# A change to a kernel

A Trainium2 kernel in Tile for eight cores. Each change is traced through the code before it is run; then its result is given, and at the end why.

## The reference

~~~python
import numpy as np
import jax
import jax.numpy as jnp
def _softmax(x, axis=-1):
    return jax.nn.softmax(x, axis=axis)
def _gelu(x):
    return jax.nn.gelu(x, approximate=True)
def _silu(x):
    return jax.nn.silu(x)
def _sigmoid(x):
    return jax.nn.sigmoid(x)
def _layernorm(x, axis=-1, eps=1e-05):
    m = jnp.mean(x, axis=axis, keepdims=True)
    v = jnp.var(x, axis=axis, keepdims=True)
    return (x - m) / jnp.sqrt(v + eps)
def _scatter_add(tgt, idx, src, axis=0):
    return tgt.at[idx].add(src)
def _segment_sum(src, seg, n):
    return jax.ops.segment_sum(src, seg, n)
kernel_name = 'mk_seq_postln_d1_jaxref_r8_19f16a'
def setup_float32(seed: int=0):
    np.random.seed(seed)
    _w = jnp.asarray
    def _L0_attn_setup():
        import jax, jax.numpy as jnp
        import numpy as np
        EMBED_DIM = 128
        key = jax.random.key(0)
        ks = jax.random.split(key, 9)
        B, S, D = (4, 512, EMBED_DIM)
        s = 1.0 / np.sqrt(D)
        inp = {'x': jax.random.normal(ks[0], (B, S, D), dtype=jnp.float32)}
        names = ['q', 'k', 'v', 'out']
        for i, n in enumerate(names):
            inp[f'w_{n}'] = jax.random.uniform(ks[1 + 2 * i], (D, D), jnp.float32, -s, s)
            inp[f'b_{n}'] = jax.random.uniform(ks[2 + 2 * i], (D,), jnp.float32, -s, s)
        return inp
    _L0_attn_in = _L0_attn_setup()
    def _L0_ffn_setup():
        import jax, jax.numpy as jnp
        import numpy as np
        IN_DIM = 128
        HIDDEN = 128
        OUT_DIM = 128
        NUM_EXPERTS = 16
        TOP_K = 2
        ROUTER_TEMP = 1.0
        LN_EPS = 1e-05
        def _layernorm(h, g, b):
            mu = jnp.mean(h, axis=-1, keepdims=True)
            var = jnp.mean(jnp.square(h - mu), axis=-1, keepdims=True)
            return (h - mu) * jax.lax.rsqrt(var + LN_EPS) * g + b
        key = jax.random.key(0)
        ks = jax.random.split(key, 8)
        s_in = 1.0 / np.sqrt(IN_DIM)
        s_h = 1.0 / np.sqrt(HIDDEN)
        x = jax.random.normal(ks[0], (4, 256, IN_DIM), dtype=jnp.float32)
        Wr = jax.random.uniform(ks[1], (IN_DIM, NUM_EXPERTS), jnp.float32, -s_in, s_in)
        br = jax.random.uniform(ks[2], (NUM_EXPERTS,), jnp.float32, -s_in, s_in)
        W1 = jax.random.uniform(ks[3], (NUM_EXPERTS, IN_DIM, HIDDEN), jnp.float32, -s_in, s_in)
        b1 = jax.random.uniform(ks[4], (NUM_EXPERTS, HIDDEN), jnp.float32, -s_in, s_in)
        g1 = jnp.ones((NUM_EXPERTS, HIDDEN), jnp.float32)
        be1 = jnp.zeros((NUM_EXPERTS, HIDDEN), jnp.float32)
        W2 = jax.random.uniform(ks[5], (NUM_EXPERTS, HIDDEN, OUT_DIM), jnp.float32, -s_h, s_h)
        b2 = jax.random.uniform(ks[6], (NUM_EXPERTS, OUT_DIM), jnp.float32, -s_h, s_h)
        return {'x': x, 'Wr': Wr, 'br': br, 'W1': W1, 'b1': b1, 'g1': g1, 'be1': be1, 'W2': W2, 'b2': b2}
    _L0_ffn_in = _L0_ffn_setup()
    _d = {'L0_attn_x': _L0_attn_in['x'], 'L0_attn_w_q': _L0_attn_in['w_q'], 'L0_attn_b_q': _L0_attn_in['b_q'], 'L0_attn_w_k': _L0_attn_in['w_k'], 'L0_attn_b_k': _L0_attn_in['b_k'], 'L0_attn_w_v': _L0_attn_in['w_v'], 'L0_attn_b_v': _L0_attn_in['b_v'], 'L0_attn_w_out': _L0_attn_in['w_out'], 'L0_attn_b_out': _L0_attn_in['b_out'], 'L0_ffn_Wr': _L0_ffn_in['Wr'], 'L0_ffn_br': _L0_ffn_in['br'], 'L0_ffn_W1': _L0_ffn_in['W1'], 'L0_ffn_b1': _L0_ffn_in['b1'], 'L0_ffn_g1': _L0_ffn_in['g1'], 'L0_ffn_be1': _L0_ffn_in['be1'], 'L0_ffn_W2': _L0_ffn_in['W2'], 'L0_ffn_b2': _L0_ffn_in['b2']}
    _x0 = _d['L0_attn_x']
    _d['L0_attn_x'] = jax.random.normal(jax.random.fold_in(jax.random.key(0), 1), (8, 1024, 128), dtype=_x0.dtype)
    del _x0
    return _d
def reference_float32(L0_attn_x, L0_attn_w_q, L0_attn_b_q, L0_attn_w_k, L0_attn_b_k, L0_attn_w_v, L0_attn_b_v, L0_attn_w_out, L0_attn_b_out, L0_ffn_Wr, L0_ffn_br, L0_ffn_W1, L0_ffn_b1, L0_ffn_g1, L0_ffn_be1, L0_ffn_W2, L0_ffn_b2):
    def _L0_attn_ref(x, w_q, b_q, w_k, b_k, w_v, b_v, w_out, b_out):
        import jax, jax.numpy as jnp
        import numpy as np
        EMBED_DIM = 128
        D = x.shape[-1]
        scaling = 1.0 / jnp.sqrt(jnp.asarray(D, x.dtype))
        q = jnp.einsum('bsd,ed->bse', x, w_q) + b_q
        k = jnp.einsum('bsd,ed->bse', x, w_k) + b_k
        v = jnp.einsum('bsd,ed->bse', x, w_v) + b_v
        scores = jnp.einsum('bqd,bkd->bqk', q, k) * scaling
        attn = jax.nn.softmax(scores, axis=-1)
        out = jnp.einsum('bqk,bkd->bqd', attn, v)
        return jnp.einsum('bsd,ed->bse', out, w_out) + b_out
    def _L0_ffn_ref(x, Wr, br, W1, b1, g1, be1, W2, b2):
        import jax, jax.numpy as jnp
        import numpy as np
        IN_DIM = 128
        HIDDEN = 128
        OUT_DIM = 128
        NUM_EXPERTS = 16
        TOP_K = 2
        ROUTER_TEMP = 1.0
        LN_EPS = 1e-05
        def _layernorm(h, g, b):
            mu = jnp.mean(h, axis=-1, keepdims=True)
            var = jnp.mean(jnp.square(h - mu), axis=-1, keepdims=True)
            return (h - mu) * jax.lax.rsqrt(var + LN_EPS) * g + b
        orig_shape = x.shape[:-1]
        x_flat = x.reshape(-1, x.shape[-1])
        logits = (x_flat @ Wr + br) / max(ROUTER_TEMP, 1e-06)
        probs = jax.nn.softmax(logits, axis=-1)
        topk_w, topk_idx = jax.lax.top_k(probs, TOP_K)
        topk_w = topk_w / jnp.clip(jnp.sum(topk_w, axis=-1, keepdims=True), 1e-09)
        h = jnp.einsum('nc,ech->neh', x_flat, W1) + b1
        h = _layernorm(h, g1, be1)
        h = jax.nn.gelu(h, approximate=False)
        expert_out = jnp.einsum('neh,eho->neo', h, W2) + b2
        sel = jnp.take_along_axis(expert_out, topk_idx[:, :, None], axis=1)
        y_flat = jnp.sum(sel * topk_w[:, :, None], axis=1)
        return y_flat.reshape(*orig_shape, y_flat.shape[-1])
    x = L0_attn_x
    x = _layernorm(x + _L0_attn_ref(x, L0_attn_w_q, L0_attn_b_q, L0_attn_w_k, L0_attn_b_k, L0_attn_w_v, L0_attn_b_v, L0_attn_w_out, L0_attn_b_out), axis=-1)
    x = _layernorm(x + _L0_ffn_ref(x, L0_ffn_Wr, L0_ffn_br, L0_ffn_W1, L0_ffn_b1, L0_ffn_g1, L0_ffn_be1, L0_ffn_W2, L0_ffn_b2), axis=-1)
    return x
_drawn_inputs = setup_float32
def setup_float32(seed=0):
    import zlib
    import numpy as np
    out = dict(_drawn_inputs(seed))
    spreads = {'L0_ffn_g1': (1.0, 0.2), 'L0_ffn_be1': (0.0, 0.292)}
    factors = {'L0_attn_b_q': 21.397, 'L0_attn_b_k': 64.0}
    for name, (base, spread) in spreads.items():
        noise = np.random.default_rng([zlib.crc32(name.encode()), seed]).standard_normal(out[name].shape)
        drawn = base * np.exp(spread * noise) if base else spread * noise
        out[name] = jnp.asarray(drawn.astype(out[name].dtype))
    for name, factor in factors.items():
        out[name] = (out[name] * factor).astype(out[name].dtype)
    return out
def setup_inputs():
    return {k: jnp.asarray(v).astype(jnp.bfloat16) for k, v in setup_float32(0).items()}
def reference(**inputs):
    out = reference_float32(**{k: v.astype(jnp.float32) for k, v in inputs.items()})
    return jax.tree.map(lambda v: v.astype(jnp.bfloat16), out)
~~~

## The kernel

This version passes the check below.

~~~python
import concourse.tile as tile
import concourse.bass as bass
from concourse import mybir
dt = mybir.dt
AF = mybir.ActivationFunctionType
ALU = mybir.AluOpType
AX = mybir.AxisListType
BF = dt.bfloat16
F32 = dt.float32
I32 = dt.int32
ISQ = 1.0 / (128.0 ** 0.5)
BETA = 0.25
def input_shard_spec():
    return {"L0_attn_x": (("core_a", "core_b", "hbm"), None, None)}
def kernel(tc, ins, outs):
    nc = tc.nc
    V, S, G, T = nc.vector, nc.scalar, nc.gpsimd, nc.tensor
    out = outs[0]
    PS = bass.MemoryType.PSUM
    with (
        tc.tile_pool(name="c", bufs=1) as c,
        tc.tile_pool(name="w", bufs=6) as wk,
        tc.tile_pool(name="ck", bufs=6) as ck,
        tc.tile_pool(name="s", bufs=6) as sm,
        tc.tile_pool(name="pq", bufs=5, space=PS) as pq,
        tc.tile_pool(name="ph", bufs=3, space=PS) as ph,
    ):
        ET = mybir.EngineType
        with tc.manual_schedule(engines={ET.PE, ET.Activation, ET.DVE, ET.Pool}):
            zero = c.tile([128, 512], BF, name="zero")
            V.memset(zero[:], 0.0)
            fb = ph.tile([128, 512], F32, name="h")
            for _ in range(8):
                T.matmul(fb[:], zero[:, 0:128], zero[:], start=True, stop=True)
            xb = c.tile([128, 8, 128], BF, name="xb")
            nc.sync.dma_start(out=xb[:], in_=ins["L0_attn_x"][0].rearrange("(p t) c -> p t c", t=8))
            wl = {}
            for n, e in (("k", S), ("q", S), ("v", nc.sync), ("out", S)):
                wl[n] = c.tile([128, 128], BF, name="w" + n)
                e.dma_start(out=wl[n][:], in_=ins["L0_attn_w_" + n][:, :])
            bq = c.tile([128, 1], BF, name="bq")
            nc.sync.dma_start(out=bq[:], in_=ins["L0_attn_b_q"][:].unsqueeze(1))
            wr = c.tile([128, 16], BF, name="wr")
            nc.sync.dma_start(out=wr[:], in_=ins["L0_ffn_Wr"][:, :])
            w1 = c.tile([128, 16, 128], BF, name="w1")
            nc.sync.dma_start(out=w1[:], in_=ins["L0_ffn_W1"][:].rearrange("e c h -> c e h"))
            bv = c.tile([128, 1], BF, name="bv")
            nc.sync.dma_start(out=bv[:], in_=ins["L0_attn_b_v"][:].unsqueeze(1))
            boc = c.tile([128, 1], BF, name="boc")
            nc.sync.dma_start(out=boc[:], in_=ins["L0_attn_b_out"][:].unsqueeze(1))
            w2 = c.tile([128, 16, 128], BF, name="w2")
            nc.sync.dma_start(out=w2[:], in_=ins["L0_ffn_W2"][:].rearrange("e h o -> h e o"))
            b1 = c.tile([16, 128], BF, name="b1")
            nc.sync.dma_start(out=b1[:], in_=ins["L0_ffn_b1"][:, :])
            be = c.tile([16, 128], BF, name="be")
            nc.sync.dma_start(out=be[:], in_=ins["L0_ffn_be1"][:, :])
            b2 = c.tile([16, 128], BF, name="b2")
            nc.sync.dma_start(out=b2[:], in_=ins["L0_ffn_b2"][:, :])
            brb = c.tile([128, 16], BF, name="brb")
            nc.sync.dma_start(out=brb[:], in_=ins["L0_ffn_br"][:].partition_broadcast(128))
            gb = c.tile([128, 8, 128], BF, name="gb")
            gv = ins["L0_ffn_g1"][:].rearrange("(j two) h -> two j h", two=2)
            nc.sync.dma_start(out=gb[0:64], in_=gv[0].partition_broadcast(64))
            nc.sync.dma_start(out=gb[64:128], in_=gv[1].partition_broadcast(64))
            ir = c.tile([128, 128], dt.int16, name="ir")
            G.iota(ir[:], pattern=[[1, 128]], base=0, channel_multiplier=0)
            ipi = c.tile([128, 1], dt.int16, name="ipi")
            G.iota(ipi[:], pattern=[[0, 1]], base=0, channel_multiplier=1)
            ip = c.tile([128, 1], F32, name="ip")
            V.tensor_copy(ip[:], ipi[:])
            idn = c.tile([128, 128], BF, name="idn")
            V.tensor_scalar(idn[:], ir[:], ip[:], None, ALU.is_equal)
            Gc = c.tile([128, 144], BF, name="Gc")
            V.tensor_scalar(Gc[:, 0:128], idn[:], -1.0 / 128, None, ALU.add)
            cen = Gc[:, 0:128]
            tri = c.tile([128, 128], BF, name="tri")
            V.tensor_scalar(tri[:], ir[:], ip[:], None, ALU.is_ge)
            iA = c.tile([128, 40], BF, name="iA")
            V.tensor_scalar(iA[:], ir[:, 0:40], 1.0, None, ALU.add)
            iB = c.tile([128, 40], BF, name="iB")
            V.tensor_scalar(iB[:], ir[:, 0:40], -1.0, 40.0, ALU.mult, ALU.add)
            b1s = c.tile([1, 128], BF, name="b1s")
            V.memset(b1s[:], 1.0 / (128 * BETA))
            nbeta = c.tile([128, 1], F32, name="nbeta")
            V.memset(nbeta[:], -BETA)
            Mall = c.tile([128, 8, 16], BF, name="Mall")
            one = c.tile([128, 128], BF, name="one")
            G.memset(one[:], 1.0)
            n40 = c.tile([128, 1], F32, name="n40")
            n24 = c.tile([128, 128], BF, name="n24")
            G.memset(n24[:], -24.0 / 128)
            xs2 = c.tile([128, 9], F32, name="xs2")
            uz = c.tile([128, 9], BF, name="uz")
            z4 = c.tile([128, 1], F32, name="z4")
            safe = c.tile([128, 1], F32, name="safe")
            fl = c.tile([128, 1], F32, name="fl")
            fi = c.tile([128, 1], I32, name="fi")
            evf = c.tile([128, 8, 1], F32, name="evf")
            D = []
            for i in range(8):
                d = c.tile([128, 16, 64], BF, name=f"D{i}")
                dw = c.tile([128, 16, 64], BF, name=f"DW{i}")
                D.append((d, dw))
            def rsq_steps(v, n, E, y, scale=1.0 / 128):
                t = sm.tile([128, n], F32, name="rst")
                u = sm.tile([128, n], F32, name="rsu")
                st = [
                    lambda: E.tensor_scalar(u[:], v, scale, 1e-5, ALU.mult, ALU.add),
                    lambda: E.tensor_scalar(y.bitcast(I32), u[:].bitcast(I32), -0.5, float(0x5F3759DF), ALU.mult, ALU.add),
                ]
                for _ in range(2):
                    st.append(lambda: E.tensor_tensor(t[:], y, y, ALU.mult))
                    if E is V:
                        st.append(lambda: E.scalar_tensor_tensor(t[:], t[:], -0.5, u[:], ALU.mult, ALU.mult))
                        st.append(lambda: E.scalar_tensor_tensor(y, t[:], 1.5, y, ALU.add, ALU.mult))
                    else:
                        st.append(lambda: E.tensor_tensor(t[:], t[:], u[:], ALU.mult))
                        st.append(lambda: E.tensor_scalar(t[:], t[:], -0.5, 1.5, ALU.mult, ALU.add))
                        st.append(lambda: E.tensor_tensor(y, t[:], y, ALU.mult))
                return st
            def weave(*lists):
                for k in range(max(len(x) for x in lists)):
                    for x in lists:
                        if k < len(x):
                            x[k]()
            def fill(ps, n):
                for _ in range(n):
                    T.matmul(ps, zero[:, 0:128], zero[:, 0:ps.shape[-1]], start=True, stop=True, skip_group_check=True)
            for i in range(8):
                dw = D[i][1]
                G.memset(dw[:, :, 40:64] if i % 2 == 0 else dw[:, :, 0:24], 0.0)
            ind = c.tile([16, 16, 64], BF, name="ind")
            V.tensor_copy(ind[:], idn[0:16, 0:16].unsqueeze(2).to_broadcast([16, 16, 64]))
            indf = ind[:].rearrange("p a b -> p (a b)")
            Va = c.tile([128, 8, 145], BF, name="Va")
            G.memset(Va[:, :, 144:145], 1.0)
            p0 = pq.tile([128, 512], F32, name="q")
            T.matmul(p0[:, 0:128], wl["q"][:], wl["k"][:], start=True, stop=True)
            T.matmul(p0[:, 128:129], wl["k"][:], bq[:], start=True, stop=True)
            T.matmul(p0[0:1, 256:384], bq[:], wl["k"][:], start=True, stop=True)
            Mb = c.tile([128, 128], BF, name="Mb")
            S.mul(Mb[:], p0[:, 0:128], ISQ)
            cr = c.tile([1, 128], BF, name="cr")
            S.mul(cr[:], p0[0:1, 256:384], ISQ / 8)
            cq = c.tile([128, 1], F32, name="cq")
            S.mul(cq[:], p0[:, 128:129], ISQ)
            jg = c.tile([128, 8, 128], BF, name="jg")
            V.tensor_tensor(jg[:], xb[:], xb[:], ALU.mult)
            V.tensor_reduce(xs2[:, 0:8], jg[:], AX.X, ALU.add)
            G.tensor_scalar(xs2[:, 0:8], xs2[:, 0:8], 64.0, 12800.0, ALU.add, ALU.min)
            G.tensor_scalar(xs2[:, 0:8], xs2[:, 0:8], 1.0 / 128, None, ALU.mult)
            for k in range(4):
                o = uz if k == 3 else xs2
                G.tensor_tensor(o[:, 0:8], xs2[:, 0:8], xs2[:, 0:8], ALU.mult)
            xTp = pq.tile([128, 8, 128], BF, name="q")
            for t in range(8):
                T.transpose(xTp[:, t], xb[:, t], idn[:])
            T.matmul(p0[:, 384:512], Mb[:], Mb[:], start=True, stop=False)
            T.matmul(p0[:, 384:512], cr[:], cr[:], start=False, stop=True)
            S.activation(p0[:, 0:128], p0[:, 384:512], AF.Square, accum_out=xs2[:, 8:9])
            S.activation(xs2[:, 8:9], xs2[:, 8:9], AF.Square)
            S.activation(uz[:, 8:9], xs2[:, 8:9], AF.Square)
            xT = c.tile([128, 8, 128], BF, name="xT")
            V.tensor_copy(xT[:, 0:4], xTp[:, 0:4])
            V.tensor_copy(xT[:, 4:8], xTp[:, 4:8])
            xTf = xT[:].rearrange("p a b -> p (a b)")
            qT = c.tile([128, 1024], BF, name="qT")
            for i in range(2):
                qp = pq.tile([128, 512], F32, name="q")
                T.matmul(qp[:], Mb[:], xTf[:, i * 512:(i + 1) * 512], start=True, stop=True)
                if i == 0:
                    S.activation(qT[:, 0:512], qp[:], AF.Identity, bias=cq[:])
                    kp = ph.tile([128, 512], F32, name="h")
                    for t in range(8):
                        T.matmul(kp[:, 0:1], one[:], uz[:, t:t + 1], start=(t == 0), stop=(t == 7))
                    T.matmul(kp[:, 1:2], one[:], uz[:, 8:9], start=True, stop=True)
                    V.tensor_scalar(z4[:], kp[:, 1:2], 1e-35, None, ALU.add)
                    V.tensor_scalar(safe[:], kp[:, 0:1], z4[:], (80.0 / 128) ** 16 / 128 ** 3, ALU.mult, ALU.is_le)
                else:
                    V.tensor_scalar(qT[:, 512:1024], qp[:], cq[:], None, ALU.add)
            PT = c.tile([128, 8, 1024], BF, name="PT")
            scn = [0]
            def scores(n):
                for _ in range(n):
                    k = scn[0]
                    scn[0] += 1
                    h, kb = k // 8, k % 8
                    sp = ph.tile([128, 512], F32, name="h")
                    T.matmul(sp[:], xT[:, kb], qT[:, h * 512:(h + 1) * 512], start=True, stop=True)
                    S.activation(PT[:, kb, h * 512:(h + 1) * 512], sp[:], AF.Exp, scale=safe[:])
            w1c = c.tile([128, 16, 128], BF, name="w1c")
            wm1 = c.tile([128, 16], F32, name="wm1")
            f1 = c.tile([128, 16, 64], F32, name="wf1")
            f2 = c.tile([128, 16, 32], F32, name="wf2")
            f3 = c.tile([128, 16, 16], F32, name="wf3")
            def w1_sums():
                G.tensor_tensor(f1[:], w1[:, :, 0:64], w1[:, :, 64:128], ALU.add)
                G.tensor_tensor(f2[:], f1[:, :, 0:32], f1[:, :, 32:64], ALU.add)
                G.tensor_tensor(f3[:], f2[:, :, 0:16], f2[:, :, 16:32], ALU.add)
                V.tensor_reduce(wm1[:], f3[:], AX.X, ALU.add)
                bm = c.tile([16, 1], F32, name="bm1")
                bc = c.tile([16, 128], BF, name="b1c")
                V.tensor_reduce(bm[:], b1[:], AX.X, ALU.add)
                V.tensor_scalar(bm[:], bm[:], 1.0 / 128, None, ALU.mult)
                V.tensor_scalar(bc[:], b1[:], bm[:], None, ALU.subtract)
                nc.sync.dma_start(out=b1r[:], in_=bc[:])
                G.tensor_scalar(wm1[:], wm1[:], 1.0 / 128, None, ALU.mult)
                for k in range(4):
                    ks = slice(4 * k, 4 * k + 4)
                    G.tensor_tensor(w1h[:, ks], w1[:, ks], wm1[:, ks].unsqueeze(2).to_broadcast([128, 4, 128]), ALU.subtract)
            w1h = c.tile([128, 16, 128], BF, name="w1h")
            b1r = c.tile([1, 16, 128], BF, name="b1r")
            def centre_w1(k):
                ks = slice(4 * k, 4 * k + 4)
                wp = pq.tile([128, 4, 128], F32, name="q")
                T.matmul(wp[:], cen, w1h[:, ks], start=True, stop=False)
                T.matmul(wp[:], b1s[:], b1r[:, ks], start=False, stop=True)
                S.copy(w1c[:, ks], wp[:])
            scores(3)
            p1 = pq.tile([128, 512], F32, name="q")
            T.matmul(p1[:, 0:16], cen, wr[:], start=True, stop=True)
            V.tensor_copy(Gc[:, 128:144], p1[:, 0:16])
            wrl = c.tile([128, 16], BF, name="wrl")
            V.tensor_tensor(wrl[:], p1[:, 0:16], Gc[:, 128:144], ALU.subtract)
            scores(1)
            p2 = pq.tile([128, 512], F32, name="q")
            T.matmul(p2[:, 0:144], wl["out"][:], Gc[:], start=True, stop=True)
            wo2 = c.tile([128, 144], BF, name="wo2")
            V.tensor_copy(wo2[:], p2[:, 0:144])
            scores(1)
            p3 = pq.tile([128, 512], F32, name="q")
            T.matmul(p3[:, 0:144], wl["v"][:], wo2[:], start=True, stop=True)
            T.matmul(p3[:, 144:288], bv[:].to_broadcast([128, 128]), wo2[:], start=True, stop=False)
            T.matmul(p3[:, 144:288], boc[:].to_broadcast([128, 128]), Gc[:], start=False, stop=True)
            Ua = c.tile([128, 144], BF, name="Ua")
            V.tensor_copy(Ua[:], p3[:, 0:144])
            bo = c.tile([128, 144], F32, name="bo")
            V.tensor_copy(bo[:], p3[:, 144:288])
            scores(1)
            for h in range(3):
                n = (3, 3, 2)[h]
                vp = pq.tile([128, 512], F32, name="q")
                for i in range(n):
                    T.matmul(vp[:, i * 144:(i + 1) * 144], xT[:, 3 * h + i], Ua[:], start=True, stop=True)
                V.tensor_tensor(Va[:, 3 * h:3 * h + n, 0:144], vp[:, 0:n * 144].rearrange("p (a b) -> p a b", b=144),
                                bo[:].unsqueeze(1).to_broadcast([128, n, 144]), ALU.add)
                scores(1)
            xc = c.tile([128, 8, 144], F32, name="xc")
            for h in range(3):
                n = (3, 3, 2)[h]
                rp = pq.tile([128, 512], F32, name="q")
                for i in range(n):
                    T.matmul(rp[:, i * 144:(i + 1) * 144], xT[:, 3 * h + i], Gc[:], start=True, stop=True)
                    T.matmul(rp[:, i * 144 + 128:(i + 1) * 144], xT[:, 3 * h + i], wrl[:], start=False, stop=True,
                             skip_group_check=True)
                V.tensor_copy(xc[:, 3 * h:3 * h + n], rp[:, 0:n * 144].rearrange("p (a b) -> p a b", b=144))
                if h:
                    scores(1)
            w1_sums()
            br = c.tile([128, 16], F32, name="br")
            V.scalar_tensor_tensor(br[:], ir[:, 0:16], -1e-6, brb[:], ALU.mult, ALU.add)
            x1 = c.tile([128, 8, 128], BF, name="x1")
            R = [dict() for _ in range(4)]
            A = [dict() for _ in range(2)]
            def av_tile(h, i, sc=False):
                if i == 0:
                    A[h]["za"] = wk.tile([128, 4, 144], F32, name="za", bufs=2)
                    A[h]["ri"] = sm.tile([128, 4], F32, name="ri")
                    A[h]["vs"] = sm.tile([128, 4], F32, name="vs")
                if i % 2 == 0:
                    A[h]["av"] = pq.tile([128, 512], F32, name="q")
                za, ri, vs, av = A[h]["za"], A[h]["ri"], A[h]["vs"], A[h]["av"]
                t = 4 * h + i
                o = (i % 2) * 145
                for kb in range(8):
                    T.matmul(av[:, o:o + 145], PT[:, kb, t * 128:(t + 1) * 128], Va[:, kb], start=(kb == 0), stop=(kb == 7))
                    if kb == 3 and sc:
                        scores(1)
                if sc:
                    scores(1)
                A[h][i] = av
            def av_z(h, i):
                za, ri, vs, av = A[h]["za"], A[h]["ri"], A[h]["vs"], A[h][i]
                t = 4 * h + i
                o = (i % 2) * 145
                jk = wk.tile([128, 128], BF, name="jv")
                return [
                    lambda: V.reciprocal(ri[:, i:i + 1], av[:, o + 144:o + 145]),
                    lambda: V.scalar_tensor_tensor(za[:, i], av[:, o:o + 144], ri[:, i:i + 1], xc[:, t], ALU.mult, ALU.add),
                    lambda: V.tensor_tensor_reduce(jk[:], za[:, i, 0:128], za[:, i, 0:128], 1.0, 0.0, ALU.mult, ALU.add,
                                                   vs[:, i:i + 1]),
                ]
            def rt_n(h):
                A[h]["rs"] = sm.tile([128, 4], F32, name="rs")
                return rsq_steps(A[h]["vs"][:], 4, V, A[h]["rs"][:])
            def rt_l(h, nf=0):
                za, rs = A[h]["za"], A[h]["rs"]
                l = sm.tile([128, 4, 16], F32, name="l")
                m8 = sm.tile([128, 4, 8], F32, name="m8")
                M = Mall[:, 4 * h:4 * h + 4]
                def xn(i):
                    V.tensor_scalar(x1[:, 4 * h + i], za[:, i, 0:128], rs[:, i:i + 1], BETA, ALU.mult, ALU.add)
                V.tensor_tensor(l[:], za[:, :, 128:144], rs[:].unsqueeze(2).to_broadcast([128, 4, 16]), ALU.mult)
                xn(0)
                V.tensor_tensor(l[:], l[:], br[:].unsqueeze(1).to_broadcast([128, 4, 16]), ALU.add)
                xn(1)
                for i in range(4):
                    V.max(m8[:, i], l[:, i])
                xn(2)
                V.tensor_tensor(M, l[:], m8[:, :, 1:2].to_broadcast([128, 4, 16]), ALU.is_ge)
                cp = pq.tile([128, 512], F32, name="q")
                fill(cp[:], nf)
                T.matmul(cp[:, 0:64], tri[:], M.rearrange("p a b -> p (a b)"), start=True, stop=True)
                xn(3)
                ex = sm.tile([128, 4, 16], F32, name="ex")
                V.tensor_tensor(ex[:], l[:], m8[:, :, 0:1].to_broadcast([128, 4, 16]), ALU.subtract)
                S.activation(ex[:], ex[:], AF.Exp)
                pm = sm.tile([128, 4, 16], BF, name="pm")
                V.tensor_tensor(pm[:], cp[:, 0:64].rearrange("p (a b) -> p a b", a=4), M, ALU.mult)
                A[h].update(M=M, ex=ex, pm=pm)
                for g in (2 * h, 2 * h + 1):
                    R[g]["dd"] = [D[2 * g], D[2 * g + 1]]
            def win(i):
                return slice(0, 40) if i % 2 == 0 else slice(24, 64)
            def rt_d(h, i):
                io = iA if i % 2 == 0 else iB
                V.tensor_tensor(D[4 * h + i][0][:, :, win(i)], io[:].unsqueeze(1).to_broadcast([128, 16, 40]),
                                A[h]["pm"][:, i].unsqueeze(2).to_broadcast([128, 16, 40]), ALU.is_equal)
            def rt_w(h):
                ex, M = A[h]["ex"], A[h]["M"]
                zs = sm.tile([128, 4], F32, name="zs")
                W = sm.tile([128, 4, 16], BF, name="W")
                A[h]["W"] = W
                for g in (2 * h, 2 * h + 1):
                    R[g]["W"] = W[:, 2 * (g % 2):2 * (g % 2) + 2]
                return [
                    lambda: V.tensor_tensor(ex[:], ex[:], M, ALU.mult),
                    lambda: V.tensor_reduce(zs[:], ex[:], AX.X, ALU.add),
                    lambda: V.tensor_scalar(zs[:], zs[:], 1e-9, None, ALU.max),
                    lambda: V.reciprocal(zs[:], zs[:]),
                    lambda: V.tensor_tensor(W[:], ex[:], zs[:].unsqueeze(2).to_broadcast([128, 4, 16]), ALU.mult),
                ]
            def rt_dw(h, i):
                d, dw = D[4 * h + i]
                G.tensor_tensor(dw[:, :, win(i)], d[:, :, win(i)], A[h]["W"][:, i].unsqueeze(2).to_broadcast([128, 16, 40]),
                                ALU.mult)
            def ct(g):
                wt = pq.tile([16, 2, 128], BF, name="q")
                for i in range(2):
                    T.transpose(wt[:, i], R[g]["W"][:, i], idn[:])
                WT = ck.tile([16, 2, 128], BF, name="WT")
                R[g]["WT"] = WT
                th = [lambda: V.tensor_copy(WT[:], wt[:])]
                for i in range(2):
                    cps = pq.tile([128, 8, 128], BF, name="q")
                    dwf = R[g]["dd"][i][1][:].rearrange("p a b -> p (a b)")
                    for j in range(8):
                        T.transpose(cps[:, j], dwf[:, j * 128:(j + 1) * 128], idn[:])
                    C = ck.tile([128, 8, 128], BF, name="C")
                    R[g]["C%d" % i] = C
                    if i == 0:
                        S.copy(C[:], cps[:])
                    else:
                        th.append(lambda C=C, cps=cps: V.tensor_copy(C[:], cps[:]))
                return th
            def check():
                G.tensor_scalar(n40[:], safe[:], -1040.0, 1000.0, ALU.mult, ALU.add)
                k = pq.tile([128, 512], F32, name="q")
                Mv = Mall[:].rearrange("p (g i) e -> p i g e", i=2)
                T.matmul(k[:, 0:128], one[:], Mall[:].rearrange("p a b -> p (a b)"), start=True, stop=True)
                for i in range(2):
                    T.matmul(k[:, 128:192], one[:], Mv[:, i], start=(i == 0), stop=False)
                T.matmul(k[:, 128:192], n24[:], one[:, 0:64], start=False, stop=True)
                jk = wk.tile([128, 192], BF, name="jf", bufs=1)
                S.activation(jk[:], k[:, 0:192], AF.Relu, bias=n40[:], accum_out=fl[:])
                cc.remote_dma_broadcast_einops(evf[:], fl[:], remote_sem=cc.sems[4], repeat="R p f -> S p R f")
                cc.wait_inc(cc.sems[4], 16, acquire=[evf[:]])
            def anyflag():
                G.tensor_tensor(fs[:, 0:4], evf[:, 0:4, 0], evf[:, 4:8, 0], ALU.add)
                G.tensor_tensor(fs[:, 0:2], fs[:, 0:2], fs[:, 2:4], ALU.add)
                G.tensor_tensor(fs[:, 0:1], fs[:, 0:1], fs[:, 1:2], ALU.add)
                G.tensor_scalar(fi[:], fs[:, 0:1], 0.5, None, ALU.is_gt)
            fs = c.tile([128, 4], F32, name="fs")
            os = x1
            evs = c.tile([128, 8, 1024], BF, name="evs")
            def slow():
                gT = c.tile([128, 16], BF, name="gT")
                bT = c.tile([128, 16], BF, name="bT")
                for d, n in ((gT, "g1"), (bT, "be1")):
                    nc.sync.dma_start(out=d[:], in_=ins["L0_ffn_" + n][:, :].rearrange("e h -> h e"))
                gF = c.tile([128, 16], F32, name="gF")
                bF = c.tile([128, 16], F32, name="bF")
                V.tensor_copy(gF[:], gT[:])
                V.tensor_copy(bF[:], bT[:])
                with tc.For_i(0, 8, 1) as t:
                    P = wk.tile([128, 1024], BF, name="sP", bufs=1)
                    mx = sm.tile([128, 3], F32, name="smx", bufs=1)
                    sp = []
                    for i in range(2):
                        sp.append(ph.tile([128, 512], F32, name="h"))
                        T.matmul(sp[i][:], qT[:, bass.ds(t * 128, 128)], xTf[:, i * 512:(i + 1) * 512], start=True, stop=True)
                        V.tensor_reduce(mx[:, i:i + 1], sp[i][:], AX.X, ALU.max)
                    V.tensor_tensor(mx[:, 2:3], mx[:, 0:1], mx[:, 1:2], ALU.max)
                    V.tensor_scalar(mx[:, 2:3], mx[:, 2:3], -1.0, None, ALU.mult)
                    for i in range(2):
                        S.activation(P[:, i * 512:(i + 1) * 512], sp[i][:], AF.Exp, bias=mx[:, 2:3])
                    pp = pq.tile([128, 8, 128], BF, name="q")
                    for kb in range(8):
                        T.transpose(pp[:, kb], P[:, kb * 128:(kb + 1) * 128], idn[:])
                    Pt = wk.tile([128, 8, 128], BF, name="sPt", bufs=1)
                    V.tensor_copy(Pt[:], pp[:])
                    av = pq.tile([128, 512], F32, name="q")
                    for kb in range(8):
                        T.matmul(av[:, 0:145], Pt[:, kb], Va[:, kb], start=(kb == 0), stop=(kb == 7))
                    z = wk.tile([128, 144], F32, name="sz", bufs=1)
                    q = sm.tile([128, 4], F32, name="sq", bufs=1)
                    jk = wk.tile([128, 128], F32, name="sjk", bufs=1)
                    V.reciprocal(q[:, 0:1], av[:, 144:145])
                    V.scalar_tensor_tensor(z[:], av[:, 0:144], q[:, 0:1], xc[:, bass.ds(t, 1)].rearrange("p a b -> p (a b)"),
                                           ALU.mult, ALU.add)
                    V.tensor_tensor_reduce(jk[:], z[:, 0:128], z[:, 0:128], 1.0, 0.0, ALU.mult, ALU.add, q[:, 1:2])
                    weave(rsq_steps(q[:, 1:2], 1, V, q[:, 2:3]))
                    y1 = wk.tile([128, 128], BF, name="sy", bufs=1)
                    V.tensor_scalar(y1[:], z[:, 0:128], q[:, 2:3], BETA, ALU.mult, ALU.add)
                    l = sm.tile([128, 16], F32, name="sl", bufs=1)
                    m8 = sm.tile([128, 8], F32, name="sm8", bufs=1)
                    M = sm.tile([128, 16], F32, name="sM", bufs=1)
                    W = sm.tile([128, 16], F32, name="sW", bufs=1)
                    Wb = sm.tile([128, 16], BF, name="sWb", bufs=1)
                    V.scalar_tensor_tensor(l[:], z[:, 128:144], q[:, 2:3], br[:], ALU.mult, ALU.add)
                    V.max(m8[:], l[:])
                    V.tensor_scalar(M[:], l[:], m8[:, 1:2], None, ALU.is_ge)
                    V.tensor_scalar(l[:], l[:], m8[:, 0:1], None, ALU.subtract)
                    S.activation(W[:], l[:], AF.Exp)
                    V.tensor_tensor(W[:], W[:], M[:], ALU.mult)
                    V.tensor_reduce(q[:, 3:4], W[:], AX.X, ALU.add)
                    V.tensor_scalar(q[:, 3:4], q[:, 3:4], 1e-9, None, ALU.max)
                    V.reciprocal(q[:, 3:4], q[:, 3:4])
                    V.tensor_scalar(W[:], W[:], q[:, 3:4], None, ALU.mult)
                    V.tensor_copy(Wb[:], W[:])
                    tp = pq.tile([128, 2, 128], BF, name="q")
                    T.transpose(tp[:, 0], y1[:], idn[:])
                    T.transpose(tp[0:16, 1], Wb[:], idn[:])
                    yT = wk.tile([128, 128], BF, name="syT", bufs=1)
                    WT = wk.tile([16, 128], BF, name="sWT", bufs=1)
                    V.tensor_copy(yT[:], tp[:, 0])
                    V.tensor_copy(WT[:], tp[0:16, 1])
                    ac = pq.tile([128, 512], F32, name="q")
                    T.matmul(ac[:, 0:128], idn[:], y1[:], start=True, stop=False)
                    T.matmul(ac[:, 0:128], WT[:], b2[:], start=False, stop=True)
                    acc = wk.tile([128, 128], F32, name="sac", bufs=1)
                    V.tensor_copy(acc[:], ac[:, 0:128])
                    hs = PT[:, 0:4].rearrange("p a b -> p (a b)").bitcast(F32).rearrange("p (a b) -> p a b", a=16)
                    hb = w1h
                    hv = sm.tile([128, 2, 16], F32, name="shv", bufs=1)
                    for j in range(4):
                        hp = pq.tile([128, 4, 128], F32, name="q")
                        T.matmul(hp[:], yT[:], w1c[:, 4 * j:4 * j + 4], start=True, stop=True)
                        V.tensor_copy(hs[:, 4 * j:4 * j + 4], hp[:])
                    for e in range(16):
                        V.tensor_tensor_reduce(jk[:], hs[:, e], hs[:, e], 1.0, 0.0, ALU.mult, ALU.add, hv[:, 0, e:e + 1])
                    weave(rsq_steps(hv[:, 0], 16, V, hv[:, 1]))
                    V.tensor_tensor(hb[:], hs, hv[:, 1].unsqueeze(2).to_broadcast([128, 16, 128]), ALU.mult)
                    ag = w1
                    for j in range(2):
                        up = pq.tile([128, 8, 128], BF, name="q")
                        for e in range(8):
                            T.transpose(up[:, e], hb[:, 8 * j + e], idn[:])
                        for e in range(8 * j, 8 * j + 8):
                            S.activation(ag[:, e], up[:, e - 8 * j], AF.Gelu, bias=bF[:, e:e + 1], scale=gF[:, e:e + 1])
                    for j in range(4):
                        yp = pq.tile([128, 4, 128], F32, name="q")
                        for e in range(4):
                            T.matmul(yp[:, e], ag[:, 4 * j + e], w2[:, 4 * j + e], start=True, stop=True)
                        for e in range(4):
                            V.scalar_tensor_tensor(acc[:], yp[:, e], W[:, 4 * j + e:4 * j + e + 1], acc[:], ALU.mult, ALU.add)
                    st = sm.tile([128, 6], F32, name="sst", bufs=1)
                    mv = sm.tile([128, 3], F32, name="smv", bufs=1)
                    V.bn_stats(st[:], acc[:])
                    V.bn_aggr(mv[:, 0:2], st[:])
                    weave(rsq_steps(mv[:, 1:2], 1, V, mv[:, 2:3], 1.0))
                    V.tensor_scalar(os[:, bass.ds(t, 1)].rearrange("p a b -> p (a b)"), acc[:], mv[:, 0:1], mv[:, 2:3],
                                    ALU.subtract, ALU.mult)
                cc.remote_dma_broadcast_einops(evs[:], os[:].rearrange("p a b -> p (a b)"), remote_sem=cc.sems[5],
                                               repeat="R p f -> S p R f")
                cc.wait_inc(cc.sems[5], 16, acquire=[evs[:]])
                nc.sync.dma_start(out=out[:, :, :].rearrange("r (p t) c -> p r (t c)", t=8), in_=evs[:])
            U8 = [dict() for _ in range(8)]
            def dis(u):
                g, hb = u // 2, u % 2
                dd = R[g]["dd"]
                e = slice(8 * hb, 8 * hb + 8)
                xp = pq.tile([128, 8, 64], F32, name="q")
                T.matmul(xp[:, :, 0:40], x1[:, 2 * g], dd[0][0][:, e, 0:40], start=True, stop=True)
                T.matmul(xp[:, :, 24:64], x1[:, 2 * g + 1], dd[1][0][:, e, 24:64], start=False, stop=True,
                         skip_group_check=True)
                xg = wk.tile([128, 8, 64], BF, name="xg")
                S.copy(xg[:], xp[:])
                U8[u]["xg"] = xg
            def first(u, nf=0):
                hb = u % 2
                xg = U8[u]["xg"]
                hp = ph.tile([128, 4, 128], F32, name="h")
                fill(hp[:].rearrange("p a b -> p (a b)"), nf)
                for j in range(4):
                    for q in range(2):
                        T.matmul(hp[64 * q:64 * q + 64, j], xg[:, 2 * j + q], w1c[:, 8 * hb + 2 * j + q], start=True,
                                 stop=True, tile_position=(0, 64 * q), skip_group_check=True)
                hv = sm.tile([128, 4], F32, name="hv")
                for j in range(4):
                    jk = wk.tile([128, 128], BF, name="jk")
                    S.activation(jk[:], hp[:, j], AF.Square, accum_out=hv[:, j:j + 1])
                U8[u]["hv"] = hv
                U8[u]["hp"] = hp
            def newton(u):
                U8[u]["hr"] = sm.tile([128, 4], F32, name="hr")
                return rsq_steps(U8[u]["hv"][:], 4, V, U8[u]["hr"][:])
            def norm(u):
                hb = u % 2
                hn = wk.tile([128, 4, 128], BF, name="hn")
                hg = wk.tile([128, 4, 128], BF, name="hg")
                U8[u]["hg"] = hg
                return [
                    lambda: V.tensor_tensor(hn[:], U8[u]["hp"][:], U8[u]["hr"][:].unsqueeze(2).to_broadcast([128, 4, 128]),
                                            ALU.mult),
                    lambda: V.tensor_tensor(hg[:], hn[:], gb[:, 4 * hb:4 * hb + 4], ALU.mult),
                ]
            def act(u, nf=0):
                hb = u % 2
                hg = U8[u]["hg"]
                up = pq.tile([128, 512], F32, name="q")
                fill(up[:], nf)
                T.matmul(up[:], be[:], indf[:, hb * 512:(hb + 1) * 512], start=True, stop=True)
                for j in range(4):
                    T.matmul(up[:, j * 128:(j + 1) * 128], hg[:, j], idn[:], start=False, stop=True, skip_group_check=True)
                ag = wk.tile([128, 512], BF, name="ag")
                S.activation(ag[:], up[:], AF.Gelu)
                U8[u]["ag"] = ag
            def second(u, nf=0):
                g, hb = u // 2, u % 2
                ag = U8[u]["ag"]
                yp = pq.tile([128, 4, 128], F32, name="q")
                fill(yp[:].rearrange("p a b -> p (a b)"), nf)
                for j in range(4):
                    for q in range(2):
                        T.matmul(yp[64 * q:64 * q + 64, j], ag[:, (2 * j + q) * 64:(2 * j + q + 1) * 64],
                                 w2[:, 8 * hb + 2 * j + q], start=True, stop=True, tile_position=(0, 64 * q),
                                 skip_group_check=True)
                yg = wk.tile([128, 4, 128], BF, name="yg")
                S.copy(yg[:], yp[:])
                R[g]["yg%d" % hb] = yg
            def fin(g, nf=0):
                st = sm.tile([128, 2, 6], F32, name="st")
                mv = sm.tile([128, 2, 2], F32, name="mv")
                op = pq.tile([128, 512], F32, name="q")
                th = []
                fill(op[:], nf)
                for i in range(2):
                    o = op[:, i * 128:(i + 1) * 128]
                    T.matmul(o, idn[:], x1[:, 2 * g + i], start=True, stop=False)
                    T.matmul(o, R[g]["WT"][:, i], b2[:], start=False, stop=False)
                    for j in range(8):
                        T.matmul(o, R[g]["C%d" % i][:, j], R[g]["yg%d" % (j // 4)][:, j % 4], start=False, stop=(j == 7))
                    th.append(lambda i=i, o=o: V.bn_stats(st[:, i], o))
                for i in range(2):
                    th.append(lambda i=i: V.bn_aggr(mv[:, i], st[:, i]))
                R[g]["fin"] = (op, mv)
                return th
            def fnewton(g):
                R[g]["r2"] = sm.tile([128, 2], F32, name="r2")
                return rsq_steps(R[g]["fin"][1][:, :, 1], 2, V, R[g]["r2"][:], 1.0)
            def send(g):
                op, mv = R[g]["fin"]
                r2 = R[g]["r2"]
                osb = wk.tile([128, 2, 128], BF, name="osb")
                for i in range(2):
                    V.tensor_scalar(osb[:, i], op[:, i * 128:(i + 1) * 128], mv[:, i, 0:1], r2[:, i:i + 1], ALU.subtract,
                                    ALU.mult)
                cc.remote_dma_broadcast_einops(ev[g][:], osb[:].rearrange("p a b -> p (a b)"), remote_sem=cc.sems[g],
                                               repeat="R p f -> S p R f")
                cc.wait_inc(cc.sems[g], 16, acquire=[ev[g][:]])
                nc.sync.dma_start(out=out[:, :, :].rearrange("r (p t) c -> p r t c", t=8)[:, :, 2 * g:2 * g + 2],
                                  in_=ev[g][:].rearrange("p r (t c) -> p r t c", t=2))
            ev = [c.tile([128, 8, 256], BF, name=f"ev{g}") for g in range(4)]
            with tc.collective(replica_groups=[list(range(8))], shared_outs=[e[:] for e in ev] + [evf[:], evs[:]], sems=6) as cc:
                scores(2)
                for i in range(4):
                    av_tile(0, i, sc=(scn[0] < 15))
                    weave(av_z(0, i))
                scores(16 - scn[0])
                for i in range(4):
                    av_tile(1, i)
                weave(rt_n(0))
                rt_l(0, nf=3)
                rt_d(0, 0)
                rt_d(0, 1)
                centre_w1(0)
                centre_w1(1)
                dis(0)
                centre_w1(2)
                centre_w1(3)
                dis(1)
                weave(rt_w(0), av_z(1, 0), av_z(1, 1))
                first(0)
                rt_d(0, 2)
                rt_d(0, 3)
                first(1)
                for i in range(4):
                    rt_dw(0, i)
                dis(2)
                dis(3)
                weave(newton(0), av_z(1, 2), av_z(1, 3))
                weave(norm(0))
                weave(rt_n(1), newton(1))
                act(0)
                weave(norm(1))
                first(2)
                rt_l(1)
                act(1)
                second(0)
                check()
                rt_d(1, 0)
                rt_d(1, 1)
                dis(4)
                first(3)
                second(1)
                weave(newton(2), rt_w(1))
                weave(norm(2))
                c0 = ct(0)
                dis(5)
                rt_d(1, 2)
                first(4)
                weave(newton(3), c0)
                weave(norm(3))
                act(2)
                rt_d(1, 3)
                for i in range(4):
                    rt_dw(1, i)
                f0 = fin(0)
                first(5)
                act(3)
                second(2)
                dis(6)
                weave(newton(4), f0)
                weave(norm(4))
                first(6)
                second(3)
                dis(7)
                act(4)
                weave(fnewton(0), newton(5))
                weave(norm(5))
                c1 = ct(1)
                send(0)
                first(7)
                act(5)
                second(4)
                weave(newton(6), c1)
                weave(norm(6))
                f1 = fin(1)
                second(5)
                weave(newton(7), f1)
                weave(norm(7))
                act(6)
                act(7)
                anyflag()
                c2 = ct(2)
                weave(fnewton(1), c2)
                send(1)
                second(6)
                f2 = fin(2)
                second(7)
                c3 = ct(3)
                weave(f2)
                weave(fnewton(2), c3)
                f3 = fin(3)
                send(2)
                weave(f3)
                weave(fnewton(3))
                send(3)
                flag = nc.values_load(fi[0:1, 0:1], min_val=0, max_val=1)
                with tc.If(flag > 0):
                    slow()
~~~

## The check

Each version is built for the chip and then run in the instruction-level simulator with its race detector on. The run must end, and the outputs must be finite and agree with the reference within bounds. A version can fail by a data race, a semaphore race, a deadlock, NaN or inf, wrong values, a read of memory that it has not written, or a refusal by the build. The simulator fills memory that was never written with NaN and refuses most reads of bytes that still belong to an earlier tile. Tile gives a tile its slot at its first write; tiles of one tag take their slots in the order in which the code first writes them, while other ready work may be reordered; a deadlock over slots is found when the kernel is built.

## Change 1, to the kernel above

~~~diff
--- before.py
+++ after.py
@@ -8,7 +8,7 @@
 BF = dt.bfloat16
 F32 = dt.float32
 I32 = dt.int32
-ISQ = 1.0 / (128.0 ** 0.5)
+ISQ = 100.0 / (128.0 ** 0.5)
 BETA = 0.25
 def input_shard_spec():
     return {"L0_attn_x": (("core_a", "core_b", "hbm"), None, None)}
~~~

### Trace

1. One hunk. `ISQ` goes from `1.0 / (128.0 ** 0.5)` (0.0884) to `100.0 / (128.0 ** 0.5)` (8.84). No buffer, bank, semaphore, tag, shape or index changes. Its readers are `S.mul(Mb[:], p0[:, 0:128], ISQ)`, `S.mul(cr[:], p0[0:1, 256:384], ISQ / 8)` and `S.mul(cq[:], p0[:, 128:129], ISQ)`.

2. What carries the factor? `qp` is `Mb` against `xTf`, and `qT` is `qp` plus `cq`. Both terms grow by 100, so `qT` is exactly the former projection times 100, apart from bf16 rounding. The dot product of `xT[:, kb]` with `qT` is then 100 times the reference's `scores`. The key bias drops out, being constant along a softmax row; nothing else divides by 100.

3. Is there a compensating scale? The fast exponential is `S.activation(PT[...], sp[:], AF.Exp, scale=safe[:])`. `safe` comes from an `ALU.is_le`, so it is 0 or 1 and never 0.01.

4. Which value does `safe` take? Weights are uniform within ±0.088, deviation about 0.051. An old `Mb` entry has deviation about 11.3 * 0.0026 * 0.0884 = 0.0026. A row of M times its transpose has a diagonal near 8.7e-4, and with the `cr` term a squared row sum near 2e-6. Two further `AF.Square` steps give about 1.6e-23 per partition. Summed by `one` this is about 2e-21 in `kp[:, 1:2]`.

5. For the tokens, `xs2` is near (128 + 64) / 128 = 1.5, larger for some; four squarings give 1.5^16, about 657, up to roughly 1e5. Over 1024 tokens the sum is 1e6 to 1e7. The threshold `(80.0 / 128) ** 16 / 128 ** 3` is about 2.6e-10. Formerly 1e7 * 2e-21 was far below it, so `safe` was 1. Now M M-transpose grows 1e4, its square sum 1e8, and the two squarings make that 1e32. The product is about 1e17 or more, above the threshold, so `safe` is 0.

6. Can that overflow? `uz[:, 8:9]` is near 1.6e9 and its sum near 2e11; the product stays far under 3e38. The token side is clamped by `ALU.min` to 100 before its sixteenth power, 1e32 at most. No inf here.

7. With `safe` 0 the fast path computes exp(0) = 1 for each of the sixteen score tiles, so attention is uniform. The row sum through `Va[:, :, 144:145]` is 1024 and `V.reciprocal` is finite. Raw scores have deviation near 71, finite before being multiplied by 0. Tokens beyond an expert's window match no entry of `iA` or `iB`, which loses them without producing NaN.

8. Does the fallback run? `n40` is `safe * -1040 + 1000` = 1000. The Relu sum with that bias is positive, so `fl` is positive on every core, the eight broadcast entries of `evf` sum above 0.5, and `fi` is 1. `tc.If(flag > 0)` enters `slow()` on all cores alike, so all eight senders reach `cc.sems[5]`.

9. Does `slow()` restore the right temperature? It forms `sp[i]` from `qT[:, bass.ds(t * 128, 128)]` and `xTf`, takes `mx`, negates it, and runs `AF.Exp, bias=mx[:, 2:3]` without a scale. This is a stable softmax, but of the scores times 100. At t = 0, 4 and 7 alike the greatest entry is 1, the sum is at least 1, and very negative exponents give 0. Finite, and the wrong softmax.

10. How large is the difference? True logits have deviation about 0.7, giving weights spread over many keys and an attention output that is a small average. At deviation near 71 one key takes nearly the whole weight, so the output is about one value row through `wl["out"]`, deviation about 0.33 against x of deviation 1. After `_layernorm` that shift is some tenths of a unit, and it also flips choices of the top two experts. The final normalisation does not remove either.

11. The last `out` DMA reads `evs`, acquired by `cc.wait_inc(cc.sems[5], 16, ...)`, and overwrites what `send` stored. Even if the earlier stores prevailed, they would hold uniform attention, also wrong.

12. Weighing: the scale error is certain on every schedule and reaches every output row, finite throughout. A fault latent in the newly entered `slow()` would be only possible; nothing in its printed lines shows one. The forecast is finite outputs far from the reference.

Verdict before the run: it gives wrong values (chance of passing: 2 in 100).

### Result

The version gave wrong values.

~~~text
AssertionError: relative error 3.585587e-01 > 2e-2
assert 0.35855867247411977 < 0.02
~~~

## Trying a fix

Steps 2, 3 and 9 hold and found this: the error 0.35855867 against 0.02 is the softmax of scores 100 times too large, reached through the `safe` test of step 5. Keeping `ISQ` needs the factor removed in that test and both `AF.Exp` paths.

~~~diff
--- before.py
+++ after.py
@@ -158,5 +158,5 @@
             T.matmul(p0[:, 384:512], Mb[:], Mb[:], start=True, stop=False)
             T.matmul(p0[:, 384:512], cr[:], cr[:], start=False, stop=True)
-            S.activation(p0[:, 0:128], p0[:, 384:512], AF.Square, accum_out=xs2[:, 8:9])
+            S.activation(p0[:, 0:128], p0[:, 384:512], AF.Square, scale=1e-4, accum_out=xs2[:, 8:9])
             S.activation(xs2[:, 8:9], xs2[:, 8:9], AF.Square)
             S.activation(uz[:, 8:9], xs2[:, 8:9], AF.Square)
@@ -177,4 +177,5 @@
                     V.tensor_scalar(z4[:], kp[:, 1:2], 1e-35, None, ALU.add)
                     V.tensor_scalar(safe[:], kp[:, 0:1], z4[:], (80.0 / 128) ** 16 / 128 ** 3, ALU.mult, ALU.is_le)
+                    V.tensor_scalar(z4[:], safe[:], 0.01, None, ALU.mult)
                 else:
                     V.tensor_scalar(qT[:, 512:1024], qp[:], cq[:], None, ALU.add)
@@ -188,5 +189,5 @@
                     sp = ph.tile([128, 512], F32, name="h")
                     T.matmul(sp[:], xT[:, kb], qT[:, h * 512:(h + 1) * 512], start=True, stop=True)
-                    S.activation(PT[:, kb, h * 512:(h + 1) * 512], sp[:], AF.Exp, scale=safe[:])
+                    S.activation(PT[:, kb, h * 512:(h + 1) * 512], sp[:], AF.Exp, scale=z4[:])
             w1c = c.tile([128, 16, 128], BF, name="w1c")
             wm1 = c.tile([128, 16], F32, name="wm1")
@@ -402,7 +403,7 @@
                         V.tensor_reduce(mx[:, i:i + 1], sp[i][:], AX.X, ALU.max)
                     V.tensor_tensor(mx[:, 2:3], mx[:, 0:1], mx[:, 1:2], ALU.max)
-                    V.tensor_scalar(mx[:, 2:3], mx[:, 2:3], -1.0, None, ALU.mult)
+                    V.tensor_scalar(mx[:, 2:3], mx[:, 2:3], -0.01, None, ALU.mult)
                     for i in range(2):
-                        S.activation(P[:, i * 512:(i + 1) * 512], sp[i][:], AF.Exp, bias=mx[:, 2:3])
+                        S.activation(P[:, i * 512:(i + 1) * 512], sp[i][:], AF.Exp, bias=mx[:, 2:3], scale=0.01)
                     pp = pq.tile([128, 8, 128], BF, name="q")
                     for kb in range(8):
~~~

The product in `p0[:, 384:512]` carries 100 squared, so `scale=1e-4` restores the old bound and `safe` is 1 again. `z4` then holds 0.01 and both exponentials see true scores; `n40` still reads `safe` as 0 or 1. `z4` is dead by then, so no space is added, and its reuse is ordered by Tile. What remains is slightly different bf16 rounding of `Mb` and `qT`, which might flip a close expert choice. That risk is small. Chance of passing: 93 in 100.

The patched version passed the check.

The run confirms that with `ISQ` still 100 times larger the four hunks together bring the output within bounds; it tests no hunk alone, does not show which path stored last, and was not made on a chip. If `safe` is 1 and no flag rises, as recounted, the two changed lines in `slow()` did not run and rest on reading. The patch cures the fault: the exponent is again the reference's, and no order or check is loosened. What it gives up is small: one more Vector instruction, and the factor now stands in four other places as literals. Another place to mend would be `qT`, scaled by 0.01 where `qp` is read out, which would serve both `AF.Exp` paths at once.

## Why change 1 failed

The deciding rule is arithmetic in the code and the reference: softmax does not change when a constant is added to a row, but does when the row is multiplied, so a factor on the scores has to be taken out before the exponential. Before the change `ISQ` was the reference's `scaling` itself, and both paths could take the scores from `qT` as they stood. Subtracting the row maximum in `slow()` guards only against overflow. A chip would compute the same wrong function, so it would be harmed too; not run.

The trace in hindsight. Steps 2, 3 and 9 decided it. Recounting supports the figures: `Mb` deviation 0.0026, bound 2e-21 before and 2e11 after, threshold 2.6e-10, true logit deviation about 0.7 (0.33 from `Mb`, 0.63 from `cq`), attention output after the change, with one key taking the weight, 0.33. The finite error settles step 6's doubt about inf reaching the outputs and step 12's about a fault inside `slow()` that would be met first. Which path's store stood last, steps 8 and 11, is not shown by the message; either gives wrong values. The patched version passes with the larger `ISQ` kept, which bears out that the factor left in place was the fault, and not the range or the rounding of the larger `Mb` and `qT`. No second fault showed.

To carry over. When a change alters a scale constant, follow it through every path that uses the scaled buffer, the guard and its fallback included: a fallback that subtracts the maximum prevents overflow but does not undo a wrong softmax temperature.
